# A change to a kernel

A Trainium2 kernel in raw Bass for eight cores. Each change is traced through the code before it is run; then its result is given, and at the end why.

## The inputs

From the reference program:

~~~python
kernel_name = 'mk_recurrent_d1_jaxref_1024_e88181'
def setup_inputs(seed: int = 0):
    np.random.seed(seed)
    _w = jnp.asarray
    def _L0_attn_setup():
        import jax, jax.numpy as jnp
        import numpy as np
        HEADS = 8
        KS = 4
        ST = 2
        key = jax.random.key(seed)
        k1, k2, k3, k4 = jax.random.split(key, 4)
        B, L, C = (8, 2048, 1024)
        s = C ** (-0.5)
        x = jax.random.normal(k1, (B, L, C), dtype=jnp.float32)
        w_qkv = jax.random.normal(k2, (C, 3 * C), dtype=jnp.float32) * s
        w_out = jax.random.normal(k3, (C, C), dtype=jnp.float32) * s
        b_out = jax.random.normal(k4, (C,), dtype=jnp.float32)
        return {'x': x, 'w_qkv': w_qkv, 'w_out': w_out, 'b_out': b_out}
    _L0_attn_in = _L0_attn_setup()
    def _L0_ffn_setup():
        import jax, jax.numpy as jnp
        import numpy as np
        import math
        BETA = 0.9
        THRESHOLD = 1.0
        NUM_STEPS = 5
        ALPHA = 2.0
        @jax.custom_vjp
        def spike_fn(u):
            return (u > 0).astype(u.dtype)
        def _spike_fwd(u):
            return (spike_fn(u), u)
        def _spike_bwd(u, g):
            s = jnp.pi / 2.0 * ALPHA * u
            return (g * (ALPHA / 2.0) / (1.0 + s * s),)
        spike_fn.defvjp(_spike_fwd, _spike_bwd)
        key = jax.random.key(seed)
        k1, k2, k3 = jax.random.split(key, 3)
        n_embd = 1024
        x = jax.random.normal(k1, (4, 2048, n_embd), dtype=jnp.float32)
        W_fc = jax.random.normal(k2, (4 * n_embd, n_embd), dtype=jnp.float32) / math.sqrt(n_embd)
        W_proj = jax.random.normal(k3, (n_embd, 4 * n_embd), dtype=jnp.float32) / math.sqrt(4 * n_embd)
        return {'x': x, 'W_fc': W_fc, 'W_proj': W_proj}
    _L0_ffn_in = _L0_ffn_setup()
    _d = {
        "L0_attn_x": _L0_attn_in["x"],
        "L0_attn_w_qkv": _L0_attn_in["w_qkv"],
        "L0_attn_w_out": _L0_attn_in["w_out"],
        "L0_attn_b_out": _L0_attn_in["b_out"],
        "L0_ffn_W_fc": _L0_ffn_in["W_fc"],
        "L0_ffn_W_proj": _L0_ffn_in["W_proj"],
    }
    _x0 = _d["L0_attn_x"]
    _d["L0_attn_x"] = jax.random.normal(jax.random.fold_in(jax.random.key(seed), 1), (8, 4096, 1024), dtype=_x0.dtype)
    del _x0
    return _d
~~~

## The kernel

This version passes the check below.

~~~python
import contextlib
import numpy as np
import ml_dtypes
import concourse.bass as bass
import concourse.mybir as mybir
from concourse.bass_utils import run_bass_kernel_spmd
F32 = mybir.dt.float32
BF16 = mybir.dt.bfloat16
AF = mybir.ActivationFunctionType
ALU = mybir.AluOpType
AX = mybir.AxisListType
BF = ml_dtypes.bfloat16
L = 4096
C = 1024
NH = 8
FF = 4096
NS = 8
NT = 32
NA = 33
RING = 1024 + 128
SCALE = 1.0 / 32.0
EPS = 1e-5
NEG = -1.0e30
THS = (0.24419428096993973, 0.4639691338428854, 0.6861859295255306,
       0.9059607823984763, 1.0839784132255623)
def build_consts():
    band = np.zeros((128, 128), np.float32)
    away = np.full((128, 128), NEG, np.float32)
    wneg = np.full((128, 2, 8), NEG, np.float32)
    for p in range(128):
        m = p // 2
        for w in range(2):
            for key in range(2 * m - 2 + 2 * w, 2 * m + 2 + 2 * w):
                wneg[p, w, key % 8] = 0.0
                if 0 <= key < 128:
                    band[p, key] = 1.0
                    away[p, key] = 0.0
    cb = np.concatenate([np.eye(128, dtype=np.float32), band, away], axis=1).astype(BF)
    cf = np.zeros((128, 32), np.float32)
    cf[:, 0:16] = wneg.reshape(128, 16)
    cf[:, 16] = EPS
    cf[:, 18] = 1.0
    cf[0:2, 18] = 0.0
    cf[:, 19] = 1.0
    cf[126:128, 19] = 0.0
    cf[:, 20] = 2.0
    cf[0:2, 20] = 1.0
    cf[:, 21] = 2.0
    cf[126:128, 21] = 1.0
    return cb, cf
def super_of(i):
    return min(i // 4, NS - 1)
def ring_col(i):
    s = super_of(i)
    if 124 * i >= 512 * s:
        return 512 * (s % 2) + 124 * i - 512 * s
    return 512 * ((s - 1) % 2) + 124 * i - 512 * (s - 1)
def dup_width(s):
    return 128 - 16 * s
FILL = {28: 2, 29: 4, 30: 3, 31: 3, 32: 3}
EARLY = range(29, NA)
def dense_order():
    first = [("qk", 0, h) for h in range(16)] + [("v", i, nh) for i in range(4) for nh in range(2)]
    before, after, fc = [], [], 0
    for i in range(NA):
        s, j = i // 4, i % 4
        now = [("v", i + 4, nh) for nh in range(2)] if i + 4 < NA else []
        if s + 1 < NS:
            now += [("qk", s + 1, 4 * j + h) for h in range(4)]
        now += [("fc", 0, fc + k) for k in range(FILL.get(i, 0))]
        fc += FILL.get(i, 0)
        before.append(now)
        after.append([("o", i - 2, nh) for nh in range(2)] if i >= 2 else [])
    last = [("fc", 0, fc)] + [("o", NT - 1, nh) for nh in range(2)]
    rest = [("fc", 0, n) for n in range(fc + 1, 32)] + [("fc", s, n) for s in range(1, NS) for n in range(32)]
    return first, before, after, last, rest
FIRST, BEFORE, AFTER, LAST, REST = dense_order()
DENSE = FIRST + [g for i in range(NA) for g in BEFORE[i] + AFTER[i]] + LAST + REST
DENSE_AT = {g: n for n, g in enumerate(DENSE)}
COUNT, _done = [], {"act": 0, "dve": 0}
for _kind, _w, _p in DENSE:
    _e = "dve" if _kind == "o" else "act"
    _done[_e] += 1
    COUNT.append((_e, _done[_e]))
def done_with(g):
    return DENSE_AT[g] + 1
def evacuated(g):
    return COUNT[DENSE_AT[g]][1]
def turn_xn(t):
    return t + 1 if t < 8 else 2 * (t - 8) + 10
def turn_p(i):
    return 2 * i + 9 if i < 24 else 57 + (i - 24)
def build_program():
    nc = bass.Bass("TRN2", target_bir_lowering=False)
    x_d = nc.dram_tensor("x", [L, C], F32, kind="ExternalInput").ap()
    wqkv_d = nc.dram_tensor("w_qkv", [C, 3 * C], F32, kind="ExternalInput").ap()
    wout_d = nc.dram_tensor("w_out", [C, C], F32, kind="ExternalInput").ap()
    bout_d = nc.dram_tensor("b_out", [128, C], F32, kind="ExternalInput").ap()
    wfcT_d = nc.dram_tensor("w_fcT", [C, FF], F32, kind="ExternalInput").ap()
    wprojT_d = nc.dram_tensor("w_projT", [FF, C], F32, kind="ExternalInput").ap()
    out_d = nc.dram_tensor("out", [L, C], F32, kind="ExternalOutput").ap()
    xn_sc = nc.dram_tensor("xn_sc", [NS, 128, 8 * 512], BF16, kind="Internal").ap()
    st_sc = nc.dram_tensor("st_sc", [L, C], BF16, kind="Internal").ap()
    wfc_sc = nc.dram_tensor("wfc_sc", [C, FF // 2], BF16, kind="Internal").ap()
    wpr_sc = nc.dram_tensor("wpr_sc", [FF, C], BF16, kind="Internal").ap()
    cb_np, cf_np = build_consts()
    cb_h = nc.inline_tensor(cb_np, "c_bf")
    cf_h = nc.inline_tensor(cf_np, "c_f32")
    SB_BASE = 16448
    A = {}
    def sb(name, shape, dtype, off):
        A[name] = nc.alloc_sbuf_tensor_at(name, shape, dtype, offset=SB_BASE + off)
    sb("cb", [128, 384], BF16, 211072)
    sb("cf", [128, 32], F32, 512)
    sb("zero", [128, 1], F32, 512 + 4 * 24)
    nc.const_aps.register(F32, 0.0, A["zero"].ap())
    sb("wq", [128, 8 * 3 * C], BF16, 1024)
    sb("wo", [128, 8 * C], BF16, 50176)
    sb("fcA", [128, 4 * FF], BF16, 66560)
    sb("xs", [128, 8 * C], F32, 66560)
    sb("xt", [128, 3 * C], F32, 99328)
    sb("xnb", [128, 2 * C], BF16, 111616)
    sb("qr", [128, NH * RING], BF16, 115712)
    sb("kr", [128, NH * RING], BF16, 134144)
    sb("xnT", [128, 8 * RING], BF16, 152576)
    sb("vr", [128, 5 * C], BF16, 171008)
    sb("pw", [128, 1024], BF16, 185344)
    sb("pwT", [128, 2 * 1024], BF16, 187392)
    sb("oT", [128, NH * 512], BF16, 191488)
    sb("stt", [128, 2 * C], BF16, 199680)
    sb("bo", [128, C], F32, 203776)
    sb("cc", [128, 64], F32, 207872)
    sb("cw", [128, 128], F32, 208128)
    sb("ce", [128, 128], F32, 208640)
    sb("cg", [128, 128], F32, 209152)
    sb("cm", [128, 16], F32, 209664)
    sb("cz", [128, 16], F32, 209728)
    sb("cr", [128, 16], F32, 209792)
    sb("cp", [128, 64], BF16, 209856)
    sb("bn", [128, 2 * 12], F32, 209984)
    sb("mv", [128, 2 * 4], F32, 210080)
    sb("fcB", [128, 4 * FF], BF16, 1024)
    sb("hsb", [128, 32 * 512], BF16, 33792)
    sb("xnc", [128, 2 * 4096], BF16, 99328)
    sb("prA", [128, 16 * C], BF16, 115712)
    sb("prB", [128, 16 * C], BF16, 148480)
    sb("hrl", [128, 4 * 512], BF16, 181248)
    sb("xi", [128, 3 * C], F32, 185344)
    sb("sti", [128, 2 * C], BF16, 197632)
    sb("acc", [128, 2 * C], BF16, 201728)
    sb("gsb", [128, 2 * C], BF16, 205824)
    pD = [nc.alloc_psum_tensor("pD%d" % b, [128, 512], F32) for b in range(3)]
    pS = nc.alloc_psum_tensor("pS", [128, 1024], F32)
    pT = nc.alloc_psum_tensor("pT", [128, 1024], BF16)
    pO = nc.alloc_psum_tensor("pO", [128, 1024], F32)
    pY = (pS[:, 0:512], pS[:, 512:1024], pO[:, 0:512], pO[:, 512:1024])
    eye, band, away = A["cb"][:, 0:128], A["cb"][:, 128:256], A["cb"][:, 256:384]
    qr = A["qr"][:].rearrange("p (h c) -> p h c", h=NH)
    kr = A["kr"][:].rearrange("p (h c) -> p h c", h=NH)
    xnT = A["xnT"][:].rearrange("p (k c) -> p k c", k=8)
    oT = A["oT"][:].rearrange("p (h c) -> p h c", h=NH)
    stack = contextlib.ExitStack()
    def sem(name):
        return stack.enter_context(nc.semaphore("s_" + name))
    d_c, d_bo, d_wo, d_xs, d_fa, d_fb, d_cf, d_cp = (
        sem("d_" + n) for n in ("c", "bo", "wo", "xs", "fa", "fb", "cf", "cp"))
    d_x0 = [sem("d_x0%d" % n) for n in range(8)]
    d_w = [sem("d_w%d" % n) for n in range(6)]
    d_x = [sem("d_x%d" % n) for n in range(3)]
    d_st = [sem("d_st%d" % n) for n in range(2)]
    d_p = [sem("d_p%d" % n) for n in range(4)]
    d_xn = [sem("d_xn%d" % n) for n in range(2)]
    d_i = [sem("d_i%d" % n) for n in range(3)]
    d_s = [sem("d_s%d" % n) for n in range(2)]
    d_o = [sem("d_o%d" % n) for n in range(3)]
    p_d, p_s, p_t, p_o, p_y = (sem("p_" + n) for n in ("d", "s", "t", "o", "y"))
    a_d, a_e, a_ln, a_rs, a_pt, a_ot, a_g = (
        sem("a_" + n) for n in ("d", "e", "ln", "rs", "pt", "ot", "g"))
    v_me, v_d, v_va, v_xn, v_xt, v_sm, v_cd, v_pw, v_dup, v_h, v_ac, v_ot = (
        sem("v_" + n) for n in ("me", "d", "va", "xn", "xt", "sm", "cd", "pw", "dup", "h", "ac", "ot"))
    PIECES = (range(18, 27), range(16, 18), range(0, 16), range(27, 32))
    FC_FIRST = [fc for piece in PIECES for fc in piece]
    def fc_order(s):
        return FC_FIRST if s == 0 else list(range(32))
    def x_tile(t):
        return A["xs"][:, C * t: C * t + C] if t < 8 else A["xt"][:, C * ((t - 8) % 3): C * ((t - 8) % 3) + C]
    def x_landed(t):
        return (d_x0[t], 16) if t < 8 else (d_x[(t - 8) % 3], 16 * ((t - 8) // 3 + 1))
    def tensor_engine(E):
        def dense(g):
            n = DENSE_AT[g]
            kind, w, part = g
            bank = pD[n % 3]
            if n >= 3:
                who, cnt = COUNT[n - 3]
                E.wait_ge(a_d if who == "act" else v_d, cnt)
            for kc in range(8):
                if kind == "qk":
                    if kc == 0 and w == 0 and part % 4 == 0:
                        E.wait_ge(d_w[part // 4], 16)
                    if kc == 0 and part == 0:
                        E.wait_ge(v_xt, 4 * w + 4)
                    base = 3 * C * kc + 128 * part
                    c0 = 512 * (w % 2)
                    mm = E.matmul(bank[:], A["wq"][:, base: base + 128], xnT[:, kc, c0: c0 + 512],
                                  start=(kc == 0), stop=(kc == 7))
                elif kind == "v":
                    if kc == 0 and w == 0:
                        E.wait_ge(d_w[4 + part], 16)
                    if kc == 0 and part == 0:
                        E.wait_ge(v_xt, 4 * super_of(w) + 4)
                    base = 3 * C * kc + 2 * C + 512 * part
                    c0 = ring_col(w)
                    mm = E.matmul(bank[:], xnT[:, kc, c0: c0 + 128], A["wq"][:, base: base + 512],
                                  start=(kc == 0), stop=(kc == 7))
                elif kind == "fc":
                    if kc == 0 and part == 0:
                        E.wait_ge(d_xn[w % 2], 16 * (w // 2 + 1))
                    if kc == 0 and w == 0 and part in (0, 16):
                        E.wait_ge(d_fa if part == 0 else d_fb, 64)
                    w0 = 2048 * kc + 128 * (part % 16)
                    x0 = 4096 * (w % 2) + 512 * kc
                    mm = E.matmul(bank[:], A["fcA" if part < 16 else "fcB"][:, w0: w0 + 128],
                                  A["xnc"][:, x0: x0 + 512], start=(kc == 0), stop=(kc == 7))
                else:
                    if kc == 0 and w == 0 and part == 0:
                        E.wait_ge(d_wo, 16)
                    if kc == 0 and part == 0:
                        E.wait_ge(a_ot, w + 2)
                    base = C * kc + 512 * part
                    c0 = 128 * w % 512
                    mm = E.matmul(bank[:], oT[:, kc, c0: c0 + 128], A["wo"][:, base: base + 512],
                                  start=(kc == 0), stop=(kc == 7))
            mm.then_inc(p_d, 1)
        def turn_xn_tile(t):
            E.wait_ge(v_xn, t + 1)
            if 1 <= t < 8:
                E.wait_ge(v_xt, t)
            elif t >= 8:
                E.wait_ge(a_pt, t - 8 + 1)
            for c in range(8):
                c0 = C * (t % 2) + 128 * c
                mm = E.transpose(pT[:, 128 * c: 128 * (c + 1)], A["xnb"][:, c0: c0 + 128], eye)
            mm.then_inc(p_t, 1)
        def scores(i):
            s, c0 = super_of(i), ring_col(i)
            E.wait_ge(a_d, evacuated(("qk", s, 15)))
            if i % 8 == 0 and 8 <= i < 32:
                E.wait_ge(v_dup, i // 8)
            if i > 0:
                E.wait_ge(v_sm, i)
            for b in range(2):
                E.matmul(pS[:, 512 * b: 512 * (b + 1)].rearrange("p (h j) -> p h j", h=4), eye,
                         away.unsqueeze(1).broadcast_to([128, 4, 128]), start=True, stop=False)
                for h in range(4 * b, 4 * b + 4):
                    mm = E.matmul(pS[:, 128 * h: 128 * (h + 1)], qr[:, h, c0: c0 + 128], kr[:, h, c0: c0 + 128],
                                  start=False, stop=(h % 4 == 3))
            mm.then_inc(p_s, 1)
        def turn_weights(i):
            E.wait_ge(v_pw, i + 1)
            if i + 7 < NT:
                E.wait_ge(v_xt, i + 8)
            else:
                E.wait_ge(a_pt, i)
            for h in range(NH):
                mm = E.transpose(pT[:, 128 * h: 128 * (h + 1)], A["pw"][:, 128 * h: 128 * (h + 1)], eye)
            mm.then_inc(p_t, 1)
        def attend(i):
            E.wait_ge(a_pt, i + 1)
            E.wait_ge(a_d, evacuated(("v", i, 1)))
            if i > 0:
                E.wait_ge(a_ot, i)
            for h in range(NH):
                v0 = C * (i % 5) + 128 * h
                w0 = 1024 * (i % 2) + 128 * h
                mm = E.matmul(pO[:, 128 * h: 128 * (h + 1)], A["vr"][:, v0: v0 + 128],
                              A["pwT"][:, w0: w0 + 128], start=True, stop=True)
            mm.then_inc(p_o, 1)
        E.wait_ge(d_c, 32)
        for t in range(4):
            turn_xn_tile(t)
        for n, g in enumerate(FIRST):
            dense(g)
            if n in (4, 7, 10, 13):
                turn_xn_tile(4 + (n - 4) // 3)
        scores(0)
        for i in range(NA):
            for g in BEFORE[i]:
                dense(g)
            turn_weights(i)
            if i + 1 in EARLY:
                scores(i + 1)
            for g in AFTER[i]:
                dense(g)
            if i + 8 < NT:
                turn_xn_tile(i + 8)
            attend(i)
            if i + 1 < NA and i + 1 not in EARLY:
                scores(i + 1)
        for g in LAST:
            dense(g)
        for s in range(NS):
            for g in REST:
                if g[1] == s:
                    dense(g)
            for tt in range(4):
                for nh in range(2):
                    m = 8 * s + 2 * tt + nh
                    if m >= 4:
                        E.wait_ge(v_ac, m - 3)
                    for k, fc in enumerate(fc_order(s)):
                        if m % 8 == 0:
                            E.wait_ge(v_h, 32 * s + (fc + 1 if s > 0 else max(fc_order(0)[:k + 1]) + 1))
                        if m == 0:
                            for n, piece in enumerate(PIECES):
                                if fc == piece[0]:
                                    E.wait_ge(d_p[n], 16)
                        h0 = 512 * fc + 128 * tt
                        w0 = C * (fc % 16) + 512 * nh
                        mm = E.matmul(pY[m % 4], A["hsb"][:, h0: h0 + 128],
                                      A["prA" if fc < 16 else "prB"][:, w0: w0 + 512],
                                      start=(k == 0), stop=(k == 31))
                    mm.then_inc(p_y, 1)
    def scalar_engine(E):
        def evacuate(g):
            n = DENSE_AT[g]
            kind, w, part = g
            E.wait_ge(p_d, n + 1)
            if kind == "qk":
                if part == 0 and w >= 2:
                    E.wait_ge(p_s, 4 * (w - 1) + 1)
                dst = (qr if part < 8 else kr)[:, part % 8, 512 * (w % 2): 512 * (w % 2) + 512]
            elif kind == "fc":
                if 32 * w + part >= 4:
                    E.wait_ge(v_h, 32 * w + part - 3)
                dst = A["hrl"][:, 512 * (part % 4): 512 * (part % 4) + 512]
            else:
                if part == 0 and w >= 5:
                    E.wait_ge(p_o, w - 4)
                c0 = C * (w % 5) + 512 * part
                dst = A["vr"][:, c0: c0 + 512]
            E.activation(dst, pD[n % 3][:], AF.Relu if kind == "fc" else AF.Copy).then_inc(a_d, 1)
        def rstd(t):
            mv = A["mv"][:, 4 * (t % 2): 4 * (t % 2) + 4]
            E.wait_ge(v_va, t + 1)
            E.activation(mv[:, 2:3], mv[:, 1:2], AF.Ln, bias=A["cf"][:, 16:17]).then_inc(a_ln, 1)
            E.wait_ge(a_ln, t + 1)
            E.activation(mv[:, 3:4], mv[:, 2:3], AF.Exp, scale=-0.5).then_inc(a_rs, 1)
        def take_xn(t):
            E.wait_ge(p_t, turn_xn(t))
            E.activation(xnT[:, :, 128 * t: 128 * t + 128], pT[:].rearrange("p (k c) -> p k c", k=8),
                         AF.Copy).then_inc(v_xt, 1)
        def exps(i):
            E.wait_ge(v_cd, i + 1)
            E.activation(A["ce"][:], A["cw"][:], AF.Exp, scale=SCALE).then_inc(a_e, 1)
        def take_weights(i):
            E.wait_ge(p_t, turn_p(i))
            if i >= 2:
                E.wait_ge(p_o, i - 1)
            w0 = 1024 * (i % 2)
            E.activation(A["pwT"][:, w0: w0 + 1024], pT[:], AF.Copy).then_inc(a_pt, 1)
        def take_output(i):
            lo = 0 if i == 0 else 2
            hi = 128 if i == NA - 1 else 126
            t0, t1 = 124 * i + lo, 124 * i + hi
            E.wait_ge(p_o, i + 1)
            old = (t1 - 1 - 512) // 128
            if old >= 0:
                E.wait_ge(p_d, done_with(("o", old, 1)))
            src = pO[:].rearrange("p (h c) -> p h c", h=NH)
            cut = min(t1, 512 * (t0 // 512 + 1))
            take = E.activation(oT[:, :, t0 % 512: t0 % 512 + cut - t0], src[:, :, lo: lo + cut - t0], AF.Copy)
            if cut < t1:
                take = E.activation(oT[:, :, 0: t1 - cut], src[:, :, lo + cut - t0: hi], AF.Copy)
            take.then_inc(a_ot, 1)
        E.wait_ge(d_c, 32)
        rstd(0)
        rstd(1)
        for t in range(4):
            take_xn(t)
            if t < 2:
                rstd(t + 2)
        for n, g in enumerate(FIRST):
            evacuate(g)
            if n in (0, 2, 5, 8, 11, 14):
                rstd(4 + (n + 1) // 3)
        for i in range(NA):
            if i in EARLY:
                exps(i)
            if i > 0:
                take_output(i - 1)
            if i not in EARLY:
                evacuate(BEFORE[i][0])
                exps(i)
            for n, g in enumerate(BEFORE[i][0 if i in EARLY else 1:]):
                if n == 1 and i + 10 < NT:
                    rstd(i + 10)
                evacuate(g)
            take_weights(i)
        take_output(NA - 1)
        for g in LAST:
            if g[0] == "fc":
                evacuate(g)
        def gate(tt):
            E.wait_ge(v_ac, 2 * tt + 2)
            if tt >= 2:
                E.wait_ge(v_ot, tt - 1)
            g0 = C * (tt % 2)
            E.activation(A["gsb"][:, g0: g0 + C], A["acc"][:, g0: g0 + C], AF.Silu, scale=0.2).then_inc(a_g, 1)
        for s in range(NS):
            for g in REST:
                if g[1] != s:
                    continue
                evacuate(g)
                if g[2] == 3 and s > 0:
                    gate(4 * s - 1)
            for tt in range(3):
                gate(4 * s + tt)
        gate(4 * NS - 1)
    def vector_engine(E):
        me = [0]
        def own(instr):
            me[0] += 1
            return instr.then_inc(v_me, 1)
        def statistics(t):
            b = A["bn"][:, 12 * (t % 2): 12 * (t % 2) + 12]
            mv = A["mv"][:, 4 * (t % 2): 4 * (t % 2) + 4]
            E.wait_ge(*x_landed(t))
            E.bn_stats(b[:, 0:6], x_tile(t)[:, 0:512])
            own(E.bn_stats(b[:, 6:12], x_tile(t)[:, 512:1024]))
            E.wait_ge(v_me, me[0])
            E.bn_aggr(mv[:, 0:2], b).then_inc(v_va, 1)
        def normalise(t):
            mv = A["mv"][:, 4 * (t % 2): 4 * (t % 2) + 4]
            E.wait_ge(a_rs, t + 1)
            if t >= 2:
                E.wait_ge(p_t, turn_xn(t - 2))
            E.tensor_scalar(A["xnb"][:, C * (t % 2): C * (t % 2) + C], x_tile(t),
                            mv[:, 0:1], mv[:, 3:4], ALU.subtract, ALU.mult).then_inc(v_xn, 1)
        def take_xn(t):
            s, j = t // 4, t % 4
            E.wait_ge(p_t, turn_xn(t))
            if s >= 2 and j == 0:
                E.wait_ge(p_d, done_with(("v", 4 * (s - 1), 1)))
                E.wait_ge(d_xs, 16 * (s - 1))
            src = pT[:].rearrange("p (k c) -> p k c", k=8)
            if s >= 2 and s % 2 == 0 and j == 0:
                E.tensor_copy(xnT[:, :, 1024: 1024 + dup_width(s)], src[:, :, 0: dup_width(s)])
            c0 = 512 * (s % 2) + 128 * j
            E.tensor_copy(xnT[:, :, c0: c0 + 128], src).then_inc(v_xt, 1)
        def ring_heads(s):
            n = dup_width(s)
            E.wait_ge(a_d, evacuated(("qk", s, 15)))
            E.tensor_copy(qr[:, :, 1024: 1024 + n], qr[:, :, 0:n])
            E.tensor_copy(kr[:, :, 1024: 1024 + n], kr[:, :, 0:n]).then_inc(v_dup, 1)
        def compact(i):
            E.wait_ge(p_s, i + 1)
            E.tensor_reduce(A["cc"][:].rearrange("p (h b) -> p h b", h=NH),
                            pS[:].rearrange("p (h a b) -> p h b a", h=NH, b=8),
                            AX.X, ALU.max).then_inc(v_sm, 1)
            E.wait_ge(v_sm, i + 1)
            cw = A["cw"][:].rearrange("p (w h b) -> p w h b", w=2, h=NH)
            own(E.tensor_tensor(
                cw, A["cc"][:].rearrange("p (h b) -> p h b", h=NH).unsqueeze(1).broadcast_to([128, 2, NH, 8]),
                A["cf"][:, 0:16].rearrange("p (w b) -> p w b", w=2).unsqueeze(2).broadcast_to([128, 2, NH, 8]),
                ALU.add))
            E.wait_ge(v_me, me[0])
            flat = A["cw"][:].rearrange("p (g b) -> p g b", b=8)
            own(E.tensor_reduce(A["cm"][:], flat, AX.X, ALU.max))
            E.wait_ge(v_me, me[0])
            E.tensor_tensor(flat, flat, A["cm"][:].unsqueeze(2).broadcast_to([128, 16, 8]),
                            ALU.subtract).then_inc(v_cd, 1)
        def spread(i):
            ce = A["ce"][:].rearrange("p (g b) -> p g b", b=8)
            E.wait_ge(a_e, i + 1)
            own(E.tensor_reduce(A["cz"][:], ce, AX.X, ALU.add))
            E.wait_ge(v_me, me[0])
            own(E.reciprocal(A["cr"][:], A["cz"][:]))
            E.wait_ge(v_me, me[0])
            if i == 0 or i == NA - 1:
                r0, f = (0, 18) if i == 0 else (8, 19)
                own(E.tensor_scalar(A["cr"][:, r0: r0 + 8], A["cr"][:, r0: r0 + 8], A["cf"][:, f: f + 1],
                                    None, ALU.mult))
                E.wait_ge(v_me, me[0])
            own(E.tensor_tensor(A["cg"][:].rearrange("p (g b) -> p g b", b=8), ce,
                                A["cr"][:].unsqueeze(2).broadcast_to([128, 16, 8]), ALU.mult))
            E.wait_ge(v_me, me[0])
            own(E.tensor_tensor(A["cp"][:], A["cg"][:, 0:64], A["cg"][:, 64:128], ALU.add))
            E.wait_ge(v_me, me[0])
            if i > 0:
                E.wait_ge(p_t, turn_p(i - 1))
            E.tensor_tensor(
                A["pw"][:].rearrange("p (h a b) -> p h a b", h=NH, b=8),
                A["cp"][:].rearrange("p (h b) -> p h b", h=NH).unsqueeze(2).broadcast_to([128, NH, 16, 8]),
                band.rearrange("p (a b) -> p a b", b=8).unsqueeze(1).broadcast_to([128, NH, 16, 8]),
                ALU.mult).then_inc(v_pw, 1)
        def add_bias(t, nh):
            n = DENSE_AT[("o", t, nh)]
            E.wait_ge(p_d, n + 1)
            if nh == 0 and t >= 2:
                E.wait_ge(d_st[t % 2], 16 * (t // 2))
            times = A["cf"][:, 20:21] if t == 0 else A["cf"][:, 21:22] if t == NT - 1 else 2.0
            c0 = C * (t % 2) + 512 * nh
            E.scalar_tensor_tensor(A["stt"][:, c0: c0 + 512], A["bo"][:, 512 * nh: 512 * nh + 512], times,
                                   pD[n % 3][:], ALU.mult, ALU.add).then_inc(v_d, 1)
        def square(n):
            E.wait_ge(a_d, evacuated(("fc", n // 32, n % 32)))
            h0, c0 = 512 * (n % 4), 512 * (n % 32)
            hr = A["hrl"][:, h0: h0 + 512]
            E.tensor_tensor(A["hsb"][:, c0: c0 + 512], hr, hr, ALU.mult).then_inc(v_h, 1)
        statistics(0)
        statistics(1)
        for t in range(2):
            normalise(t)
            statistics(t + 2)
        normalise(2)
        normalise(3)
        for t in range(4, 10):
            statistics(t)
            normalise(t)
            if 5 <= t <= 8:
                take_xn(t - 1)
        statistics(10)
        E.wait_ge(d_c, 32)
        E.wait_ge(d_bo, 16)
        for i in range(NA):
            compact(i)
            if i in EARLY:
                for _k, t, nh in AFTER[i - 1]:
                    add_bias(t, nh)
            spread(i)
            for kind, _s, fc in BEFORE[i]:
                if kind == "fc":
                    square(fc)
            if 1 <= i and i + 10 < NT:
                statistics(i + 10)
            if 1 <= i and i + 9 < NT:
                normalise(i + 9)
            if i + 1 not in EARLY:
                for _k, t, nh in AFTER[i]:
                    add_bias(t, nh)
            if i + 8 < NT:
                take_xn(i + 8)
            if i % 8 == 7 and i < 24:
                ring_heads(i // 4 + 1)
        for kind, t, part in LAST:
            if kind == "fc":
                square(part)
            else:
                add_bias(t, part)
        def spikes(m):
            tt, nh = m // 2, m % 2
            ah = A["acc"][:, C * (tt % 2) + 512 * nh: C * (tt % 2) + 512 * nh + 512]
            E.wait_ge(p_y, m + 1)
            if tt >= 2:
                E.wait_ge(a_g, tt - 1)
            own(E.tensor_single_scalar(ah, pY[m % 4], THS[0], ALU.is_gt))
            for k in range(1, 5):
                E.wait_ge(v_me, me[0])
                step = E.scalar_tensor_tensor(ah, pY[m % 4], THS[k], ah, ALU.is_gt, ALU.add)
                if k < 4:
                    own(step)
            step.then_inc(v_ac, 1)
        def finish(tt):
            g = A["gsb"][:, C * (tt % 2): C * (tt % 2) + C]
            xi = A["xi"][:, C * (tt % 3): C * (tt % 3) + C]
            E.wait_ge(a_g, tt + 1)
            E.wait_ge(d_s[tt % 2], 16 * (tt // 2 + 1))
            own(E.tensor_tensor(g, A["sti"][:, C * (tt % 2): C * (tt % 2) + C], g, ALU.mult))
            E.wait_ge(v_me, me[0])
            E.wait_ge(d_i[tt % 3], 16 * (tt // 3 + 1))
            E.tensor_tensor(xi, xi, g, ALU.add).then_inc(v_ot, 1)
        for s in range(NS):
            for kind, _s, fc in REST:
                if _s == s:
                    square(32 * s + fc)
                    if fc == 5 and s > 0:
                        finish(4 * s - 1)
            if s == 0:
                E.wait_ge(d_st[0], 16 * (NT // 2))
                E.wait_ge(d_st[1], 16 * (NT // 2))
            for tt in range(4):
                spikes(8 * s + 2 * tt)
                if tt > 0:
                    finish(4 * s + tt - 1)
                spikes(8 * s + 2 * tt + 1)
        finish(4 * NS - 1)
    def sync_engine(E):
        E.dma_start(A["cb"][:], cb_h.ap()).then_inc(d_c, 16)
        E.dma_start(A["cf"][:], cf_h.ap()).then_inc(d_c, 16)
        def load_x(t):
            E.dma_start(x_tile(t), x_d[128 * t: 128 * (t + 1), :]).then_inc(x_landed(t)[0], 16)
        def store_st(t):
            E.wait_ge(v_d, evacuated(("o", t, 1)))
            E.dma_start(st_sc[128 * t: 128 * (t + 1), :], A["stt"][:, C * (t % 2): C * (t % 2) + C]).then_inc(
                d_st[t % 2], 16)
        for t in range(4):
            load_x(t)
        for t in range(1, NT):
            if t == 5:
                E.dma_start(A["bo"][:], bout_d).then_inc(d_bo, 16)
            if t + 3 < NT:
                E.wait_ge(v_xn, t + 1)
                load_x(t + 3)
            if t % 4 == 0 and t > 0:
                s = t // 4 - 1
                E.wait_ge(v_xt, t)
                E.dma_start(xn_sc[s, :, :].rearrange("p (k c) -> p k c", k=8),
                            xnT[:, :, 512 * (s % 2): 512 * (s % 2) + 512]).then_inc(d_xs, 16)
            if t >= 11:
                store_st(t - 11)
        E.wait_ge(v_xt, NT)
        E.dma_start(xn_sc[NS - 1, :, :].rearrange("p (k c) -> p k c", k=8),
                    xnT[:, :, 512: 1024]).then_inc(d_xs, 16)
        def load_xn(s):
            E.dma_start(A["xnc"][:, 4096 * (s % 2): 4096 * (s % 2) + 4096], xn_sc[s, :, :]).then_inc(d_xn[s % 2], 16)
        def load_in(tt):
            E.dma_start(A["xi"][:, C * (tt % 3): C * (tt % 3) + C], x_d[128 * tt: 128 * (tt + 1), :]).then_inc(
                d_i[tt % 3], 16)
            E.dma_start(A["sti"][:, C * (tt % 2): C * (tt % 2) + C], st_sc[128 * tt: 128 * (tt + 1), :]).then_inc(
                d_s[tt % 2], 16)
        def store_out(tt):
            E.wait_ge(v_ot, tt + 1)
            E.dma_start(out_d[128 * tt: 128 * (tt + 1), :], A["xi"][:, C * (tt % 3): C * (tt % 3) + C]).then_inc(
                d_o[tt % 3], 16)
        E.wait_ge(d_xs, 16 * NS)
        load_xn(0)
        load_xn(1)
        for t in range(NT - 11, NT):
            store_st(t)
        E.wait_ge(d_st[0], 16 * (NT // 2))
        E.wait_ge(d_st[1], 16 * (NT // 2))
        load_in(0)
        load_in(1)
        for tt in range(NT):
            store_out(tt)
            if tt + 2 < NT:
                if tt >= 1:
                    E.wait_ge(d_o[(tt - 1) % 3], 16 * ((tt - 1) // 3 + 1))
                load_in(tt + 2)
            if tt % 4 == 0 and tt // 4 + 2 < NS:
                E.wait_ge(p_d, done_with(("fc", tt // 4, 31)))
                load_xn(tt // 4 + 2)
        for n in range(3):
            E.wait_ge(d_o[n], 16 * len(range(n, NT, 3)))
    def gpsimd_engine(E):
        wq3 = A["wq"][:].rearrange("p (k c) -> p k c", k=8)
        src = wqkv_d.rearrange("(k p) c -> p k c", p=128)
        for n in range(6):
            E.dma_start(wq3[:, :, 512 * n: 512 * (n + 1)], src[:, :, 512 * n: 512 * (n + 1)]).then_inc(d_w[n], 16)
        E.dma_start(A["wo"][:].rearrange("p (k c) -> p k c", k=8),
                    wout_d.rearrange("(k p) c -> p k c", p=128)).then_inc(d_wo, 16)
        def step_begins(i):
            E.wait_ge(p_d, done_with(BEFORE[i][0]))
        fc_src = wfcT_d.rearrange("(k p) c -> p k c", p=128)
        fc_sc = wfc_sc.rearrange("(k p) c -> p k c", p=128)
        pr_src = wprojT_d.rearrange("(f p) c -> p f c", p=128)
        pr_sc = wpr_sc.rearrange("(f p) c -> p f c", p=128)
        fcA = A["fcA"][:].rearrange("p (k c) -> p k c", k=8)
        fcB = A["fcB"][:].rearrange("p (k c) -> p k c", k=8)
        prA = A["prA"][:].rearrange("p (f c) -> p f c", f=16)
        prB = A["prB"][:].rearrange("p (f c) -> p f c", f=16)
        E.wait_ge(v_xn, 8)
        for b in range(4):
            step_begins(b)
            E.dma_start(fcA[:, 2 * b: 2 * b + 2, :], fc_src[:, 2 * b: 2 * b + 2, 0: FF // 2]).then_inc(d_fa, 16)
        for b in range(8):
            step_begins(4 + b)
            k0, c0 = 2 * (b // 2), 1024 * (b % 2)
            E.dma_start(fc_sc[:, k0: k0 + 2, c0: c0 + 1024],
                        fc_src[:, k0: k0 + 2, FF // 2 + c0: FF // 2 + c0 + 1024]).then_inc(d_cf, 16)
        for b in range(16):
            step_begins(12 + b)
            E.dma_start(pr_sc[:, 2 * b: 2 * b + 2, :], pr_src[:, 2 * b: 2 * b + 2, :]).then_inc(d_cp, 16)
        E.wait_ge(p_d, done_with(("v", NA - 1, 1)))
        E.wait_ge(d_cf, 16 * 8)
        for b in range(4):
            E.dma_start(fcB[:, 2 * b: 2 * b + 2, :], fc_sc[:, 2 * b: 2 * b + 2, :]).then_inc(d_fb, 16)
        E.wait_ge(d_cp, 16 * 16)
        def load_pr(n):
            f0, f1 = PIECES[n][0], PIECES[n][-1] + 1
            dst = prA[:, f0: f1, :] if f1 <= 16 else prB[:, f0 - 16: f1 - 16, :]
            E.dma_start(dst, pr_sc[:, f0: f1, :]).then_inc(d_p[n], 16)
        E.wait_ge(d_xs, 16 * NS)
        load_pr(0)
        E.wait_ge(p_s, NA)
        load_pr(1)
        load_pr(2)
        E.wait_ge(p_o, NA)
        load_pr(3)
    block = stack.enter_context(nc.Block())
    block.tensor(tensor_engine)
    block.vector(vector_engine)
    block.scalar(scalar_engine)
    block.sync(sync_engine)
    block.gpsimd(gpsimd_engine)
    stack.close()
    return nc
_CACHE = {}
def kernel(L0_attn_x, L0_attn_w_qkv, L0_attn_w_out, L0_attn_b_out,
           L0_ffn_W_fc, L0_ffn_W_proj):
    x = np.ascontiguousarray(np.asarray(L0_attn_x, np.float32))
    wqkv = np.ascontiguousarray(np.asarray(L0_attn_w_qkv, np.float32))
    wout = np.ascontiguousarray(np.asarray(L0_attn_w_out, np.float32))
    bout = np.ascontiguousarray(np.broadcast_to(np.asarray(L0_attn_b_out, np.float32).reshape(1, C), (128, C)))
    wfcT = np.ascontiguousarray(np.asarray(L0_ffn_W_fc, np.float32).T)
    wprojT = np.ascontiguousarray(np.asarray(L0_ffn_W_proj, np.float32).T)
    B = x.shape[0]
    if "nc" not in _CACHE:
        _CACHE["nc"] = build_program()
    nc = _CACHE["nc"]
    in_maps = [{"x": x[b], "w_qkv": wqkv, "w_out": wout, "b_out": bout,
                "w_fcT": wfcT, "w_projT": wprojT} for b in range(B)]
    res = run_bass_kernel_spmd(nc, in_maps, core_ids=list(range(B)))
    return np.stack([res.results[b]["out"] for b in range(B)], axis=0)
~~~

## The check

Each version is built for the chip and then run in the instruction-level simulator with its race detector on. The run must end, and the outputs must be finite and agree with the reference within bounds. A version can fail by a data race, a semaphore race, a deadlock, NaN or inf, wrong values, a read of memory that it has not written, or a refusal by the build. The simulator fills memory that was never written with NaN and refuses most reads of bytes that still belong to an earlier tile. The race detector takes semaphore waits and drains, with what follows from them, as order. Queue order serves between TensorE's matmuls and transposes, except in the row-tile case below; on another engine it does not order a compute instruction's write after an earlier compute instruction's read, whatever the distance. It also counts as data races, when nothing orders them, two engines on one PSUM bank and 32-partition quadrant, reads included; two matmuls from different row tiles of one tiling mode into one bank and quadrant; and two Pool instructions in which different Q7 cores both read or both write the same 16 partitions, the cores being counted from each operand's start partition. A wait on an engine's compute instruction covers its earlier compute instructions. Most reads of SBUF or PSUM bytes last written under another tensor's name are refused, padding included.

## Change 1, to the kernel above

~~~diff
--- before.py
+++ after.py
@@ -174,8 +174,8 @@
     d_s = [sem("d_s%d" % n) for n in range(2)]
     d_o = [sem("d_o%d" % n) for n in range(3)]
     p_d, p_s, p_t, p_o, p_y = (sem("p_" + n) for n in ("d", "s", "t", "o", "y"))
-    a_d, a_e, a_ln, a_rs, a_pt, a_ot, a_g = (
-        sem("a_" + n) for n in ("d", "e", "ln", "rs", "pt", "ot", "g"))
+    a_w, a_d, a_e, a_ln, a_rs, a_pt, a_ot, a_g = (
+        sem("a_" + n) for n in ("w", "d", "e", "ln", "rs", "pt", "ot", "g"))
     v_me, v_d, v_va, v_xn, v_xt, v_sm, v_cd, v_pw, v_dup, v_h, v_ac, v_ot = (
         sem("v_" + n) for n in ("me", "d", "va", "xn", "xt", "sm", "cd", "pw", "dup", "h", "ac", "ot"))
     PIECES = (range(18, 27), range(16, 18), range(0, 16), range(27, 32))
@@ -281,8 +281,8 @@
             turn_xn_tile(t)
         for n, g in enumerate(FIRST):
             dense(g)
-            if n in (4, 7, 10, 13):
-                turn_xn_tile(4 + (n - 4) // 3)
+            if n in (17, 19, 21, 23):
+                turn_xn_tile(4 + (n - 17) // 2)
         scores(0)
         for i in range(NA):
             for g in BEFORE[i]:
@@ -374,7 +374,9 @@
                 take = E.activation(oT[:, :, 0: t1 - cut], src[:, :, lo + cut - t0: hi], AF.Copy)
             take.then_inc(a_ot, 1)
         E.wait_ge(d_c, 32)
+        E.activation(A["mv"][:, 7:8], A["cf"][:, 18:19], AF.Ln, bias=A["cf"][:, 16:17]).then_inc(a_w, 1)
         rstd(0)
+        E.wait_ge(a_w, 1)
         rstd(1)
         for t in range(4):
             take_xn(t)
@@ -382,8 +384,8 @@
                 rstd(t + 2)
         for n, g in enumerate(FIRST):
             evacuate(g)
-            if n in (0, 2, 5, 8, 11, 14):
-                rstd(4 + (n + 1) // 3)
+            if n in (15, 17, 19, 21):
+                rstd(4 + (n - 15) // 2)
         for i in range(NA):
             if i in EARLY:
                 exps(i)
@@ -393,10 +395,15 @@
                 evacuate(BEFORE[i][0])
                 exps(i)
             for n, g in enumerate(BEFORE[i][0 if i in EARLY else 1:]):
-                if n == 1 and i + 10 < NT:
+                if n == 1 and 0 < i and i + 10 < NT:
                     rstd(i + 10)
                 evacuate(g)
+            if i == 0:
+                rstd(8)
             take_weights(i)
+            if i == 0:
+                rstd(9)
+                rstd(10)
         take_output(NA - 1)
         for g in LAST:
             if g[0] == "fc":
@@ -515,20 +522,25 @@
             statistics(t + 2)
         normalise(2)
         normalise(3)
-        for t in range(4, 10):
+        for t in range(4, 8):
             statistics(t)
             normalise(t)
-            if 5 <= t <= 8:
+            if t > 4:
                 take_xn(t - 1)
-        statistics(10)
+        take_xn(7)
         E.wait_ge(d_c, 32)
-        E.wait_ge(d_bo, 16)
         for i in range(NA):
             compact(i)
             if i in EARLY:
                 for _k, t, nh in AFTER[i - 1]:
                     add_bias(t, nh)
             spread(i)
+            if i == 0:
+                statistics(8)
+                normalise(8)
+                statistics(9)
+                normalise(9)
+                statistics(10)
             for kind, _s, fc in BEFORE[i]:
                 if kind == "fc":
                     square(fc)
@@ -536,6 +548,8 @@
                 statistics(i + 10)
             if 1 <= i and i + 9 < NT:
                 normalise(i + 9)
+            if i == 2:
+                E.wait_ge(d_bo, 16)
             if i + 1 not in EARLY:
                 for _k, t, nh in AFTER[i]:
                     add_bias(t, nh)
@@ -596,22 +610,28 @@
                 d_st[t % 2], 16)
         for t in range(4):
             load_x(t)
-        for t in range(1, NT):
-            if t == 5:
-                E.dma_start(A["bo"][:], bout_d).then_inc(d_bo, 16)
+        for t in range(4, 8):
+            if t % 2 == 0:
+                E.wait_ge(d_w[3 + (t - 4) // 2], 16)
+            load_x(t)
+        def store_xn(s):
+            E.wait_ge(v_xt, 4 * s + 4)
+            E.dma_start(xn_sc[s, :, :].rearrange("p (k c) -> p k c", k=8),
+                        xnT[:, :, 512 * (s % 2): 512 * (s % 2) + 512]).then_inc(d_xs, 16)
+        E.wait_ge(d_w[5], 16)
+        for t in range(8, 11):
+            load_x(t)
+        E.dma_start(A["bo"][:], bout_d).then_inc(d_bo, 16)
+        store_xn(0)
+        for t in range(8, NT):
             if t + 3 < NT:
                 E.wait_ge(v_xn, t + 1)
                 load_x(t + 3)
-            if t % 4 == 0 and t > 0:
-                s = t // 4 - 1
-                E.wait_ge(v_xt, t)
-                E.dma_start(xn_sc[s, :, :].rearrange("p (k c) -> p k c", k=8),
-                            xnT[:, :, 512 * (s % 2): 512 * (s % 2) + 512]).then_inc(d_xs, 16)
+            if t % 4 == 0:
+                store_xn(t // 4 - 1)
             if t >= 11:
                 store_st(t - 11)
-        E.wait_ge(v_xt, NT)
-        E.dma_start(xn_sc[NS - 1, :, :].rearrange("p (k c) -> p k c", k=8),
-                    xnT[:, :, 512: 1024]).then_inc(d_xs, 16)
+        store_xn(NS - 1)
         def load_xn(s):
             E.dma_start(A["xnc"][:, 4096 * (s % 2): 4096 * (s % 2) + 4096], xn_sc[s, :, :]).then_inc(d_xn[s % 2], 16)
         def load_in(tt):
@@ -646,6 +666,7 @@
     def gpsimd_engine(E):
         wq3 = A["wq"][:].rearrange("p (k c) -> p k c", k=8)
         src = wqkv_d.rearrange("(k p) c -> p k c", p=128)
+        E.wait_ge(d_x0[2], 16)
         for n in range(6):
             E.dma_start(wq3[:, :, 512 * n: 512 * (n + 1)], src[:, :, 512 * n: 512 * (n + 1)]).then_inc(d_w[n], 16)
         E.dma_start(A["wo"][:].rearrange("p (k c) -> p k c", k=8),
~~~

### Trace

1. Hunks in order.
- A new semaphore `a_w` is added.
- PE: the transposes of x tiles 4..7 into pT move from after dense groups 4, 7, 10, 13 to after 17, 19, 21, 23.
- ACT: a warm-up `Ln` writes `mv[:,7:8]`, and a wait on `a_w` precedes `rstd(1)`.
- ACT: `rstd(4..7)` follow evacuations 15, 17, 19, 21. `rstd(8)` comes just before `take_weights(0)`, and `rstd(9)` and `rstd(10)` just after it.
- DVE: `take_xn(7)` comes before `compact(0)`. Statistics 8..10 and normalise 8, 9 follow `spread(0)`. The `d_bo` wait moves to i=2.
- SP: loads 4..7 wait on `d_w[3]` and `d_w[4]`, loads 8..10 on `d_w[5]`. `store_xn` replaces the inline stores.
- Pool: the `wq` loads wait for `d_x0[2]`.

2. Warm-up operands. `E.activation(A["mv"][:, 7:8], A["cf"][:, 18:19], AF.Ln, bias=A["cf"][:, 16:17])` follows `E.wait_ge(d_c, 32)`, the full count of two constant loads. The input is 1, or 0 in partitions 0 and 1, and the bias is 1e-5, so ln gives about 0 or -11.5, both finite. The operands are SBUF [128,1] fp32. Eight names unpack from eight strings.

3. Does the warm-up overlap someone else's `mv` bytes? Slot 1 is columns 4..7, and column 7 is where `rstd(1)` puts its Exp. Two ACT writes with only queue order would be a doubt, but `E.wait_ge(a_w, 1)` stands before `rstd(1)`. `rstd(0)` writes columns 2 and 3, and `bn_aggr` for tile 1 writes columns 4 and 5: all disjoint. `normalise(1)` reads column 7 only after `a_rs` ≥ 2. The write is ordered against each toucher.

4. Start-up loads. SP issues x0..x3. Pool waits for x2 and issues `d_w[0..5]`. SP waits for `d_w[3]`, loads 4 and 5, waits for `d_w[4]`, loads 6 and 7, then waits for `d_w[5]` and loads 8..10. Pool's wait depends only on a load issued before any new SP wait, so no cycle appears. Each `d_w[n]` has one 16-increment.

5. Loads 8..10 lost their `v_xn` waits. Their targets are `xt` slots 0, 1, 2, bytes 99328..111616, first used here; `xs` and `fcA` end at 99328. Load 11 reuses slot 0 after `v_xn` ≥ 9, which is `normalise(8)`, past `statistics(8)`. It raises `d_x[0]` to 32 only after the 16 was consumed. Load 12 waits for `v_xn` 10, and the rest follow as t runs to 28. Tiles 4..7 go to their own `xs` slots, and `fcA` overwrites those after `E.wait_ge(v_xn, 8)`.

6. PE, ACT and DVE in FIRST. FIRST has 24 groups, so n=17, 19, 21, 23 all exist and give tiles 4, 5, 6, 7.
- Tile 4: `rstd(4)` follows evacuation 15 and needs `statistics(4)`, which follows `normalise(3)`. `normalise(4)` then sets `v_xn` 5. The PE turn after group 17 waits for `v_xn` 5 and `v_xt` 4 and gives `p_t` 5.
- Tile 5: `rstd(5)` follows evacuation 17, whose group precedes turn 4. DVE does `statistics(5)`, `normalise(5)`, `take_xn(4)`. Turn 5 waits for `v_xn` 6 and `v_xt` 5.
- Tile 6: `rstd(6)` follows evacuation 19, before turn 5. `normalise(6)` needs `p_t` 5, present. `take_xn(5)` needs `p_t` 6, turn 5.
- Tile 7: `rstd(7)` follows evacuation 21, before turn 6. `normalise(7)` needs `p_t` 6. `take_xn(6)` needs turn 6 (`p_t` 7). Turn 7 after group 23 needs `v_xn` 8 and `v_xt` 7, and `take_xn(7)` ends with `v_xt` 8.

Every wait points to something earlier in this chain.

7. Bank reuse there: group 18 waits for evacuation 15, which ACT does before `rstd(4)`. pT reuse is held by `v_xt` ≥ t for each turn, and `turn_weights(0)` waits for `v_xt` 8. The pT order remains 0..7, weights 0 (`turn_p(0)` = 9), tile 8 (`turn_xn(8)` = 10).

8. Can i=0 deadlock? PE: `scores(0)`, six BEFORE groups (v 4 needs `v_xt` 8, met), then `turn_weights(0)` on `v_pw` 1. ACT: first evacuation, `exps(0)`, five evacuations, `rstd(8)` on `v_va` 9. DVE: `compact(0)`, `spread(0)` on `a_e` 1, `v_pw` 1, `statistics(8)`. So `rstd(8)` is released with no need of the weights' copy, and `normalise(8)` follows. `take_weights(0)` needs `p_t` 9, available after `v_pw` 1 and the evacuations. Then `rstd(9)` on `statistics(9)`, `normalise(9)` on `a_rs` 10, `statistics(10)`, `rstd(10)`. Next `take_xn(8)` needs turn 8, with `v_xn` 9 and `a_pt` 1, both met. ACT's `take_output(0)` needs `p_o` 1, which waits on none of this. It drains.

9. Reuse of `bn` and `mv` in the moved block. `statistics(8)` rewrites the `bn` slot read by `bn_aggr` of tile 6; `normalise(6)` waited for `a_rs` 7, which followed `v_va` 7. `statistics(10)` follows `normalise(8)` likewise. Its `bn_aggr` overwrites the mean that `normalise(8)` read, and the `v_me` wait inside `statistics(10)` is on a later DVE instruction, so it covers that read. `rstd(10)` rewrites columns 2 and 3 after `v_va` 11, later than that read too. `xnb` slots 0 and 1 are rewritten after `p_t` 7 and 8.

10. Counts. rstd runs 0, 1, 2, 3, 4..7, 8, 9, 10, then 11 at i=1 through `0 < i`; the last is 31 at i=21. The `a_ln` and `a_rs` counts therefore agree. At i=1 DVE does statistics 11 and normalise 10, continuing the sequence.

11. xn stores. `store_xn(0)`, then t=8, 12, ..., 28 gives 1..6, then `store_xn(7)`: eight in all, meeting `16 * NS`. Column halves alternate by s % 2, and s=7 gives 512:1024 as before. `take_xn(8)` waits for `d_xs` 16. Could store 1 help meet it? Store 1 follows `v_xn` 9 and `v_xt` 8, with store 0 possibly unfinished. Before the change store 1 stood behind those very waits on the same queue, and store 0 behind `v_xt` 4, so the diff opens no new overlap. Residual doubt stays small.

12. `bo`: the first `add_bias` is in AFTER[2], reached at i=2 after `if i == 2: E.wait_ge(d_bo, 16)`. Earlier AFTER lists are empty, and SP issues the load before any store wait.

13. Weighing: no fault found. The riskiest new access is the warm-up write to `mv[:,7:8]`, closed by `E.wait_ge(a_w, 1)`. The riskiest ordering is `rstd(8)` ahead of `take_weights(0)`, closed because `statistics(8)` follows only `spread(0)`. The forecast is a pass.

Verdict before the run: it passes the check (chance of passing: 90 in 100).

### Result

The version failed with a semaphore race.

~~~text
SemaphoreRace: DVE (I-8691) waits for semaphore $103 s_d_xs >= 16, which can be met by SP (I-12813) (incremented it to 16) and also by SP (I-12817) (incremented it to 32): on hardware the wait may pass after either.
~~~

## Trying a fix

DVE's wait for `s_d_xs` >= 16 is in `take_xn(8)`. It should count `store_xn(0)`, SP's increment to 16; SP's increment to 32 is `store_xn(1)`. Before the change, load 8 was issued behind store 0, and store 1 stood behind `v_xn` 9, hence behind load 8's landing; that likely gave the order of the increments. The change issues loads 8 to 10 before `store_xn(0)`. Now `v_xn` 9 and `v_xt` 8 say nothing of store 0's completion, and store 1 does not wait for DVE's `take_xn(8)`. Store 1's engines may therefore supply part of the 16. A repair can order store 1's increment after store 0's. A completion wait in `store_xn` does so directly, covers every later pair and leaves the new load order alone.

~~~diff
--- before.py
+++ after.py
@@ -617,4 +617,6 @@
         def store_xn(s):
             E.wait_ge(v_xt, 4 * s + 4)
+            if s > 0:
+                E.wait_ge(d_xs, 16 * s)
             E.dma_start(xn_sc[s, :, :].rearrange("p (k c) -> p k c", k=8),
                         xnT[:, :, 512 * (s % 2): 512 * (s % 2) + 512]).then_inc(d_xs, 16)
~~~

Each store after the first is issued only once all earlier stores have raised `d_xs` in full, so its increment follows those that DVE's wait counts. SP's own wait cannot be met by a later store, since that store is issued behind it. No cycle arises: an issued store completes without further waits. Totals remain 128. The remaining risk is a second fault in the moved statistics or loads that this message hid; their slot reuse appears ordered. Chance of passing: 90 in 100.

The patched version passed the check.

The pass confirms that ordering the stores' increments removes the reported race; the patched version was not run on a chip. It does not prove the guessed reason why the earlier order satisfied the check. The patch cures the fault. It gives up the overlap of stores 0 and 1, and it holds what SP issues next behind each wait. Only s = 1 needed the wait. Load landings already order the pairs from stores 1 and 2 to stores 5 and 6. Store 7 stands behind `v_xt` 32, after DVE's last wait for `d_xs`, and every other wait that it can meet counts all eight stores. Placing `store_xn(0)` before loads 8 to 10 should restore the old order as well (not run).

## Why change 1 failed

The deciding rule is the Trainium skill's, from its page on DMA bandwidth and descriptors: two DMAs in flight on one semaphore can meet a wait before the first has landed. The same page says that a semaphore write lands after every earlier write of its DMA engine. Store 0 and load 8 both span 128 partitions, so load 8's landing, which `normalise(8)` had behind it, implied store 0's before the change. That the detector reads the order this way is likely, not printed.

The chip can be harmed: `take_xn(8)` may overwrite columns that store 0 still reads (not run).

The trace in hindsight. Step 11 reached the very pair and asked the right question, then closed it with "Before the change store 1 stood behind those very waits on the same queue", so "the diff opens no new overlap". It compared the names of the waits, not what they implied. Listing SP's issue order in both versions would have shown `for t in range(8, 11)` ahead of `store_xn(0)`. The pairs from stores 1 and 2 to stores 5 and 6 survive the same test: load 12, for one, is issued after store 1 and is behind `v_xn` 13, which gates store 2. No load lies between stores 6 and 7, but no wait asks for 112, and store 7 is issued after `take_xn(28)` has passed its wait for 96.

Step 5 noticed the lost `v_xn` waits but followed them only to the `xt` slots. The counts in steps 6, 10 and 11 hold on recount. One claim in step 8 is false without changing its result: `p_o` 1 does not wait "on none of this". `attend(0)` waits for `a_pt` 1 and stands behind `turn_xn_tile(8)` on the tensor engine, which waits for `v_xn` 9. Both are released by `rstd(8)` and `take_weights(0)`, which come before `take_output(0)` on the scalar engine, so there is still no deadlock. The patched version leaves all of this as it was.

To carry over. When DMA issue order on a queue changes and several DMAs share one semaphore, recheck what each wait between them proves: a wait that stays in place may have ordered the earlier DMA only because a load it depends on was issued after it.
